# A change to a kernel

A Trainium2 kernel in Tile for eight cores. Each change is traced through the code before it is run; then its result is given, and at the end why.

## The inputs

From the reference program:

~~~python
kernel_name = 'mk_adaln_ffn_d2_seqx_r8_3965dc'
~~~

The reference program's inputs, by name, type and shape, before any split over the cores:

~~~text
x: bfloat16 [8, 128, 128]
cond_8: bfloat16 [8, 8]
L0_cond_W_base: bfloat16 [128, 128]
L0_cond_b_base: bfloat16 [128]
L0_cond_As: bfloat16 [8, 16, 128]
L0_cond_Bs: bfloat16 [8, 128, 16]
L0_ffn_router_w: bfloat16 [8, 128]
L0_ffn_w1: bfloat16 [8, 512, 128]
L0_ffn_b1: bfloat16 [8, 512]
L0_ffn_w2: bfloat16 [8, 128, 512]
L0_ffn_b2: bfloat16 [8, 128]
L1_cond_W_up: bfloat16 [8, 256, 128]
L1_cond_b_up: bfloat16 [8, 256]
L1_cond_W_gate: bfloat16 [8, 256, 128]
L1_cond_b_gate: bfloat16 [8, 256]
L1_cond_W_down: bfloat16 [8, 128, 256]
L1_cond_b_down: bfloat16 [8, 128]
L1_ffn_Wg: bfloat16 [128, 8]
L1_ffn_W1: bfloat16 [8, 128, 512]
L1_ffn_b1: bfloat16 [8, 512]
L1_ffn_W2: bfloat16 [8, 512, 128]
L1_ffn_b2: bfloat16 [8, 128]
~~~

## The kernel

This version passes the check below.

~~~python
import concourse.bass as bass
from concourse import mybir
from concourse.masks import make_identity
A = mybir.ActivationFunctionType
O = mybir.AluOpType
BF = mybir.dt.bfloat16
F32 = mybir.dt.float32
ALL8 = ("core_a", "core_b", "hbm")
GROUPS = [list(range(8))]
def input_shard_spec():
    return {"x": (ALL8, None, None), "cond_8": (ALL8, None)}
def kernel(tc, ins, outs):
    nc = tc.nc
    out = outs[0]
    ins = {k: v[tuple(slice(None) for _ in v.shape)] for k, v in ins.items()}
    with tc.sbuf_pool(name="sb", bufs=1) as P:
        def sb(name, shape, dt=BF):
            return P.tile(shape, dt, name=name)
        x_tc = sb("x_tc", [128, 128])
        wbase = sb("wbase", [128, 128])
        as_n = sb("as_n", [128, 128])
        bs_n = sb("bs_n", [128, 8, 16])
        w_er = sb("w_er", [128, 1])
        condr = sb("condr", [1, 8])
        bbase = sb("bbase", [1, 128])
        rw_n = sb("rw_n", [8, 128])
        b1r = sb("b1r", [8, 512])
        b2r = sb("b2r", [8, 128])
        w1n = [sb(f"w1n{e}", [128, 4, 128]) for e in range(8)]
        w2n = [sb(f"w2n{e}", [128, 512]) for e in range(8)]
        wu_n = sb("wu_n", [128, 2, 128])
        wg_n = sb("wg_n", [128, 2, 128])
        wd_n = sb("wd_n", [128, 256])
        bu_r = sb("bu_r", [1, 256])
        bg_r = sb("bg_r", [1, 256])
        bd_r = sb("bd_r", [1, 128])
        wgs = sb("wgs", [128, 8])
        B1r = sb("B1r", [8, 512])
        B2r = sb("B2r", [8, 128])
        W1 = [sb(f"W1_{q}", [128, 2, 512]) for q in range(4)]
        W2 = [sb(f"W2_{q}", [128, 2, 4, 128]) for q in range(4)]
        nc.sync.dma_start(out=condr[:], in_=ins["cond_8"])
        nc.scalar.dma_start(out=bs_n[:], in_=ins["L0_cond_Bs"].rearrange("e o r -> o e r"))
        nc.sync.dma_start(out=x_tc[:], in_=ins["x"][0])
        nc.scalar.dma_start(out=wbase[:], in_=ins["L0_cond_W_base"])
        nc.sync.dma_start(out=as_n[:], in_=ins["L0_cond_As"].rearrange("e r c -> (e r) c"))
        nc.gpsimd.dma_start(out=w_er[:], in_=ins["cond_8"][0].unsqueeze(1).to_broadcast([8, 16]))
        nc.gpsimd.dma_start(out=bbase[:], in_=ins["L0_cond_b_base"].unsqueeze(0))
        nc.gpsimd.dma_start(out=rw_n[:], in_=ins["L0_ffn_router_w"])
        nc.gpsimd.dma_start(out=b1r[:], in_=ins["L0_ffn_b1"])
        nc.gpsimd.dma_start(out=b2r[:], in_=ins["L0_ffn_b2"])
        for e in range(8):
            nc.sync.dma_start(out=w1n[e][:], in_=ins["L0_ffn_w1"][e].rearrange("(p j) c -> p j c", j=4))
            nc.sync.dma_start(out=w2n[e][:], in_=ins["L0_ffn_w2"][e])
        cmax = sb("cmax", [1, 8], F32)
        cidx = sb("cidx", [1, 8], mybir.dt.uint32)
        nc.vector.max(cmax[:], condr[:])
        nc.vector.max_index(cidx[:], cmax[:], condr[:])
        ei = nc.sync.value_load(cidx[0:1, 0:1], min_val=0, max_val=7)
        nc.sync.dma_start(out=wu_n[:], in_=ins["L1_cond_W_up"][bass.ds(ei, 1)].rearrange("a (p j) d -> p (a j) d", j=2))
        nc.sync.dma_start(out=wg_n[:], in_=ins["L1_cond_W_gate"][bass.ds(ei, 1)].rearrange("a (p j) d -> p (a j) d", j=2))
        nc.sync.dma_start(out=wd_n[:], in_=ins["L1_cond_W_down"][bass.ds(ei, 1)].rearrange("a d h -> d (a h)"))
        nc.sync.dma_start(out=bu_r[:], in_=ins["L1_cond_b_up"][bass.ds(ei, 1)])
        nc.sync.dma_start(out=bg_r[:], in_=ins["L1_cond_b_gate"][bass.ds(ei, 1)])
        nc.sync.dma_start(out=bd_r[:], in_=ins["L1_cond_b_down"][bass.ds(ei, 1)])
        nc.sync.dma_start(out=wgs[:], in_=ins["L1_ffn_Wg"])
        nc.sync.dma_start(out=B1r[:], in_=ins["L1_ffn_b1"])
        nc.sync.dma_start(out=B2r[:], in_=ins["L1_ffn_b2"])
        for q in range(4):
            nc.sync.dma_start(out=W1[q][:], in_=ins["L1_ffn_W1"][2 * q:2 * q + 2].rearrange("e h f -> h e f"))
            nc.sync.dma_start(out=W2[q][:], in_=ins["L1_ffn_W2"][2 * q:2 * q + 2].rearrange("e (p j) h -> p e j h", j=4))
        idf = sb("idf", [128, 128], F32)
        idb = sb("idb", [128, 128])
        sel = sb("sel", [40, 8, 128])
        ones = sb("ones", [1, 128])
        LT = sb("LT", [128, 128])
        wdg = sb("wdg", [128, 2, 40], F32)
        wgd = sb("wgd", [128, 40])
        make_identity(nc, idf[:])
        nc.vector.tensor_copy(idb[:], idf[:])
        nc.vector.memset(ones[:], 1.0)
        nc.vector.memset(sel[:], 0.0)
        nc.vector.tensor_copy(sel[0:8], idf[0:8, 0:8].unsqueeze(2).to_broadcast([8, 8, 128]))
        nc.vector.tensor_copy(sel[32:40], idf[32:40, 32:40].unsqueeze(2).to_broadcast([8, 8, 128]))
        nc.gpsimd.memset(LT[:], 0.0)
        nc.gpsimd.memset(wdg[:], 0.0)
        nc.gpsimd.memset(wgd[:], 0.0)
        bsT = sb("bsT", [128, 128])
        weh = sb("weh", [128, 128])
        wel = sb("wel", [128, 128])
        xT = sb("xT", [128, 128])
        xch = sb("xch", [128, 128])
        xcl = sb("xcl", [128, 128])
        rwT = sb("rwT", [128, 8])
        b1c = sb("b1c", [128, 4, 8], F32)
        wT = [sb(f"wT{e}", [128, 8, 128]) for e in range(8)]
        acc = sb("acc", [128, 128], F32)
        g = sb("g", [128, 8], F32)
        gb = sb("gb", [128, 8])
        gT = sb("gT", [8, 128])
        x1h = sb("x1h", [128, 128])
        x1l = sb("x1l", [128, 128])
        wuT = sb("wuT", [128, 6, 128])
        bdc = sb("bdc", [128, 1])
        with tc.psum_pool(name="p0", bufs=2) as Q, tc.sbuf_pool(name="s0", bufs=2) as S:
            pt = Q.tile([128, 1024], BF, name="pt", tag="tp")
            nc.tensor.transpose(pt[:, 0:128], bs_n[:].rearrange("o e r -> o (e r)"), idb[:])
            nc.tensor.transpose(pt[:, 128:256], x_tc[:], idb[:])
            nc.tensor.transpose(pt[:, 256:264], rw_n[:], idb[0:8, 0:8])
            for j in range(4):
                nc.tensor.transpose(pt[:, 264 + 8 * j:272 + 8 * j], b1r[:, j::4], idb[0:8, 0:8])
            nc.vector.tensor_scalar(bsT[:], pt[:, 0:128], w_er[:, 0:1], 2.0, O.mult, O.mult)
            nc.vector.tensor_copy(xT[:], pt[:, 128:256])
            nc.vector.tensor_copy(rwT[:], pt[:, 256:264])
            nc.vector.tensor_copy(b1c[:], pt[:, 264:296].rearrange("p (j e) -> p j e", j=4))
            pw = Q.tile([128, 128], F32, name="pw", tag="sm")
            nc.tensor.matmul(pw[:], lhsT=wbase[:], rhs=idb[:], start=True, stop=False)
            nc.tensor.matmul(pw[:], lhsT=as_n[:], rhs=bsT[:], start=False, stop=True)
            nc.scalar.activation(weh[:], pw[:], A.Copy)
            nc.vector.tensor_tensor(wel[:], pw[:], weh[:], O.subtract)
            px = Q.tile([128, 128], F32, name="px", tag="sm")
            nc.tensor.matmul(px[:], lhsT=bbase[:], rhs=ones[:], start=True, stop=False)
            nc.tensor.matmul(px[:], lhsT=weh[:], rhs=xT[:], start=False, stop=False)
            nc.tensor.matmul(px[:], lhsT=wel[:], rhs=xT[:], start=False, stop=True)
            nc.scalar.activation(xch[:], px[:], A.Copy)
            nc.vector.tensor_tensor(xcl[:], px[:], xch[:], O.subtract)
            pl = Q.tile([128, 8], F32, name="pl", tag="sm")
            nc.tensor.matmul(pl[:], lhsT=xch[:], rhs=rwT[:], start=True, stop=False)
            nc.tensor.matmul(pl[:], lhsT=xcl[:], rhs=rwT[:], start=False, stop=True)
            lg = sb("lg", [128, 8], F32)
            m8 = sb("m8", [128, 8], F32)
            th = sb("th", [128, 8], F32)
            ee = sb("ee", [128, 8], F32)
            zz = sb("zz", [128, 4], F32)
            nc.vector.tensor_copy(lg[:], pl[:])
            nc.vector.max(m8[:], lg[:])
            nc.vector.tensor_scalar(ee[:], lg[:], m8[:, 0:1], None, O.subtract)
            nc.scalar.activation(th[:], ee[:], A.Tanh, scale=0.5)
            nc.vector.tensor_scalar(ee[:], th[:], -1.0, 1.0, O.mult, O.add)
            nc.vector.reciprocal(ee[:], ee[:])
            nc.vector.scalar_tensor_tensor(ee[:], th[:], 1.0, ee[:], O.add, O.mult, accum_out=zz[:, 0:1])
            nc.vector.scalar_tensor_tensor(ee[:], lg[:], m8[:, 1:2], ee[:], O.is_ge, O.mult, accum_out=zz[:, 1:2])
            nc.vector.scalar_tensor_tensor(zz[:, 2:3], zz[:, 0:1], 1e-9, zz[:, 1:2], O.mult, O.add)
            nc.vector.reciprocal(zz[:, 3:4], zz[:, 2:3])
            nc.vector.tensor_scalar(g[:], ee[:], zz[:, 3:4], None, O.mult)
            nc.vector.tensor_copy(gb[:], g[:])
            pg = Q.tile([8, 128], BF, name="pg", tag="sm")
            nc.tensor.transpose(pg[:], gb[:], idb[:])
            nc.vector.tensor_copy(gT[:], pg[:])
            pa = Q.tile([128, 128], F32, name="pa", tag="sm")
            nc.tensor.matmul(pa[:], lhsT=idb[:], rhs=x_tc[:], start=True, stop=False)
            nc.tensor.matmul(pa[:], lhsT=gT[:], rhs=b2r[:], start=False, stop=True)
            nc.scalar.activation(acc[:], pa[:], A.Copy)
            def transp(e):
                t = Q.tile([128, 8, 128], BF, name="t", tag="tp")
                for j in range(4):
                    nc.tensor.transpose(t[:, j], w1n[e][:, j], idb[:])
                for j in range(4):
                    nc.tensor.transpose(t[:, 4 + j], w2n[e][:, j::4], idb[:])
                nc.vector.tensor_copy(wT[e][:], t[:])
            hts = {}
            def up(e):
                u = Q.tile([128, 4, 128], F32, name="u", tag="up")
                h = S.tile([128, 4, 128], BF, name="h", tag="h")
                for j in range(4):
                    nc.tensor.matmul(u[:, j], lhsT=wT[e][:, j], rhs=xch[:], start=True, stop=True)
                for j in range(4):
                    nc.scalar.activation(h[:, j], u[:, j], A.Relu, bias=b1c[:, j, e:e + 1])
                hts[e] = h
            def down(e):
                y = Q.tile([128, 128], F32, name="y", tag="y")
                h = hts[e]
                for j in range(4):
                    nc.tensor.matmul(y[:], lhsT=h[:, j], rhs=wT[e][:, 4 + j], start=(j == 0), stop=(j == 3))
                nc.vector.scalar_tensor_tensor(acc[:], y[:], g[:, e:e + 1], acc[:], O.mult, O.add)
            transp(0)
            transp(1)
            up(0)
            for e in range(8):
                if e + 2 < 8:
                    transp(e + 2)
                if e + 1 < 8:
                    up(e + 1)
                down(e)
                if e == 5:
                    t = Q.tile([128, 8, 128], BF, name="t", tag="tp")
                    for j in range(2):
                        nc.tensor.transpose(t[:, j], wu_n[:, j], idb[:])
                        nc.tensor.transpose(t[:, 2 + j], wg_n[:, j], idb[:])
                        nc.tensor.transpose(t[:, 4 + j], wd_n[:, j::2], idb[:])
                    nc.vector.tensor_copy(wuT[:], t[:, 0:6])
                    pd = Q.tile([128, 3, 8], F32, name="pd", tag="sm")
                    for j in range(2):
                        nc.tensor.matmul(pd[:, j], lhsT=wd_n[:, j::2], rhs=wgs[:], start=True, stop=True)
                    nc.tensor.matmul(pd[:, 2, 0:1], lhsT=bd_r[:], rhs=ones[:, 0:1], start=True, stop=True)
                    nc.vector.tensor_copy(wdg[:, :, 0:8], pd[:, 0:2])
                    nc.vector.tensor_copy(wdg[:, :, 32:40], pd[:, 0:2])
                    nc.vector.tensor_copy(bdc[:], pd[:, 2, 0:1])
                    nc.vector.tensor_copy(wgd[:, 0:8], wgs[:])
                    nc.vector.tensor_copy(wgd[:, 32:40], wgs[:])
            px1 = Q.tile([128, 128], F32, name="px1", tag="sm")
            nc.tensor.transpose(px1[:], acc[:], idf[:])
            nc.scalar.activation(x1h[:], px1[:], A.Copy)
            nc.vector.tensor_tensor(x1l[:], px1[:], x1h[:], O.subtract)
        sil = sb("sil", [128, 2, 128], F32)
        hid = sb("hid", [128, 2, 128], F32)
        hidb = sb("hidb", [128, 2, 128])
        xc1 = sb("xc1", [128, 128])
        LA = sb("LA", [64, 8, 128])
        sc = sb("sc", [128, 8], F32)
        nsc = sb("nsc", [128, 8], F32)
        G = sb("G", [128, 8], F32)
        cnt = sb("cnt", [128, 8], F32)
        gm = sb("gm", [128, 8], F32)
        ob = sb("ob", [128, 128])
        every = sb("every", [128, 8, 128])
        with tc.psum_pool(name="p1", bufs=2) as Q, tc.sbuf_pool(name="s1", bufs=2) as S:
            pu = Q.tile([128, 2, 512], F32, name="pu", tag="rk")
            pgt = Q.tile([128, 2, 512], F32, name="pgt", tag="rk")
            for j in range(2):
                nc.tensor.matmul(pu[:, j, 0:128], lhsT=bu_r[:, j::2], rhs=ones[:], start=True, stop=False)
                nc.tensor.matmul(pgt[:, j, 0:128], lhsT=bg_r[:, j::2], rhs=ones[:], start=True, stop=False)
            for src, last in ((x1h, False), (x1l, True)):
                for j in range(2):
                    nc.tensor.matmul(pu[:, j, 0:128], lhsT=wuT[:, j], rhs=src[:], start=False, stop=last)
                for j in range(2):
                    nc.tensor.matmul(pgt[:, j, 0:128], lhsT=wuT[:, 2 + j], rhs=src[:], start=False, stop=last)
            nc.scalar.activation(sil[:], pu[:, :, 0:128], A.Silu)
            nc.vector.tensor_tensor(hid[:], sil[:], pgt[:, :, 0:128], O.mult)
            nc.scalar.activation(hidb[:], hid[:], A.Copy)
            ps = Q.tile([40, 128], F32, name="ps", tag="up")
            nc.tensor.matmul(ps[:], lhsT=wgd[:], rhs=bdc[:, 0:1].to_broadcast([128, 128]), start=True, stop=False)
            for j in range(2):
                nc.tensor.matmul(ps[:], lhsT=wdg[:, j], rhs=hid[:, j], start=False, stop=(j == 1))
            pc = Q.tile([128, 128], F32, name="pc", tag="up")
            nc.tensor.matmul(pc[:], lhsT=bd_r[:], rhs=ones[:], start=True, stop=False)
            for j in range(2):
                nc.tensor.matmul(pc[:], lhsT=wuT[:, 4 + j], rhs=hidb[:, j], start=False, stop=(j == 1))
            nc.vector.tensor_copy(LT[0:40], ps[:])
            nc.vector.tensor_tensor(LT[32:40], ps[32:40], LT[32:40], O.subtract)
            with tc.collective(replica_groups=GROUPS, shared_outs=[LA[:]], sems=1) as cc:
                (recv,) = cc.sems
                cc.remote_dma_broadcast_einops(LA[:], LT[0:64], remote_sem=recv, repeat="R p f -> S p R f")
                cc.wait_inc(recv, 16, acquire=[LA[:]])
            nc.scalar.activation(xc1[:], pc[:], A.Copy)
            po = Q.tile([128, 8], F32, name="po", tag="up")
            nc.tensor.matmul(po[:], lhsT=LT[0:40], rhs=sel[:, :, 0], start=True, stop=True)
            nc.vector.tensor_copy(sc[:], po[:])
            nc.vector.tensor_scalar(nsc[:], po[:], -1.0, None, O.mult)
            nc.scalar.activation(G[:], sc[:], A.Tanh, scale=0.5)
            nc.vector.tensor_scalar(G[:], G[:], 0.5, 0.5, O.mult, O.add)
            ys = [Q.tile([128, 4, 128], F32, name=f"ys{i}", tag="y") for i in range(2)]
            hs = {}
            def up1(e):
                u = Q.tile([128, 4, 128], F32, name="u1", tag="up")
                h = S.tile([128, 4, 128], BF, name="h1", tag="h")
                w = W1[e // 2][:, e % 2]
                for j in range(4):
                    nc.tensor.matmul(u[:, j], lhsT=B1r[:, j::4], rhs=sel[0:8, e], start=True, stop=False)
                    nc.tensor.matmul(u[:, j], lhsT=w[:, j::4], rhs=xc1[:], start=False, stop=True)
                nc.scalar.activation(h[:], u[:], A.Gelu)
                hs[e] = h
            def down1(e):
                y = ys[e // 4][:, e % 4]
                w = W2[e // 2][:, e % 2]
                nc.tensor.matmul(y, lhsT=sel[0:8, e], rhs=B2r[:], start=True, stop=False)
                for j in range(4):
                    nc.tensor.matmul(y, lhsT=hs[e][:, j], rhs=w[:, j], start=False, stop=(j == 3))
            for e in range(8):
                up1(e)
                if e:
                    down1(e - 1)
            down1(7)
            for n, e in enumerate(range(8)):
                r = Q.tile([128, 2, 512], F32, name="r", tag="rk")
                for k in range(2):
                    nc.tensor.matmul(r[:, k], lhsT=sel[:, e], rhs=LA[0:40, 4 * k:4 * k + 4].rearrange("p r t -> p (r t)"), start=True, stop=True)
                junk = S.tile([128, 2, 512], BF, name="junk", tag="junk")
                if e % 2 == 0:
                    nc.vector.tensor_scalar(junk[:], r[:], sc[:, e:e + 1], 0.0, O.is_gt, O.add, accum_out=cnt[:, e:e + 1])
                    nc.vector.scalar_tensor_tensor(gm[:, e:e + 1], cnt[:, e:e + 1], 255.5, G[:, e:e + 1], O.is_lt, O.mult)
                else:
                    nc.scalar.activation(junk[:], r[:], A.Sign, bias=nsc[:, e:e + 1], accum_out=cnt[:, e:e + 1])
                    nc.vector.scalar_tensor_tensor(gm[:, e:e + 1], cnt[:, e:e + 1], -512.0, G[:, e:e + 1], O.is_lt, O.mult)
                dst = ob if n == 7 else acc
                nc.vector.scalar_tensor_tensor(dst[:], ys[e // 4][:, e % 4], gm[:, e:e + 1], acc[:], O.mult, O.add)
            with tc.collective(replica_groups=GROUPS, shared_outs=[every[:]], sems=1) as cc:
                (recv,) = cc.sems
                cc.remote_dma_broadcast_einops(every[:], ob[:], remote_sem=recv, repeat="R p f -> S p R f")
                cc.wait_inc(recv, 16, acquire=[every[:]])
            nc.sync.dma_start(out=out.rearrange("r p f -> p r f"), in_=every[:])
~~~

## The check

Each version is built for the chip and then run in the instruction-level simulator with its race detector on. The run must end, and the outputs must be finite and agree with the reference within bounds. A version can fail by a data race, a semaphore race, a deadlock, NaN or inf, wrong values, a read of memory that it has not written, or a refusal by the build. The simulator fills memory that was never written with NaN and refuses most reads of bytes that still belong to an earlier tile. Tile gives a tile its slot at its first write; tiles of one tag take their slots in the order in which the code first writes them, while other ready work may be reordered; a deadlock over slots is found when the kernel is built.

## Change 1, to the kernel above

~~~diff
--- before.py
+++ after.py
@@ -3,6 +3,7 @@
 from concourse.masks import make_identity
 A = mybir.ActivationFunctionType
 O = mybir.AluOpType
+E = mybir.EngineType
 BF = mybir.dt.bfloat16
 F32 = mybir.dt.float32
 ALL8 = ("core_a", "core_b", "hbm")
@@ -13,78 +14,40 @@
     nc = tc.nc
     out = outs[0]
     ins = {k: v[tuple(slice(None) for _ in v.shape)] for k, v in ins.items()}
-    with tc.sbuf_pool(name="sb", bufs=1) as P:
+    with tc.sbuf_pool(name="sb", bufs=1) as P, tc.psum_pool(name="ps", bufs=1) as Q:
         def sb(name, shape, dt=BF):
             return P.tile(shape, dt, name=name)
+        def ps(name, shape, bank, dt=F32):
+            return Q.tile(shape, dt, name=name, offset=2048 * bank)
         x_tc = sb("x_tc", [128, 128])
         wbase = sb("wbase", [128, 128])
         as_n = sb("as_n", [128, 128])
         bs_n = sb("bs_n", [128, 8, 16])
         w_er = sb("w_er", [128, 1])
         condr = sb("condr", [1, 8])
-        bbase = sb("bbase", [1, 128])
-        rw_n = sb("rw_n", [8, 128])
-        b1r = sb("b1r", [8, 512])
-        b2r = sb("b2r", [8, 128])
+        padA = sb("padA", [128, 896])
+        rw_n, b1r, b2r, bbase = padA[:, 0:128], padA[:, 128:640], padA[:, 640:768], padA[:, 768:896]
+        padB = sb("padB", [128, 1280])
+        B1r, B2r, bd_r = padB[:, 0:512], padB[:, 512:640], padB[:, 640:768]
+        bu_r, bg_r = padB[:, 768:1024], padB[:, 1024:1280]
         w1n = [sb(f"w1n{e}", [128, 4, 128]) for e in range(8)]
         w2n = [sb(f"w2n{e}", [128, 512]) for e in range(8)]
         wu_n = sb("wu_n", [128, 2, 128])
         wg_n = sb("wg_n", [128, 2, 128])
         wd_n = sb("wd_n", [128, 256])
-        bu_r = sb("bu_r", [1, 256])
-        bg_r = sb("bg_r", [1, 256])
-        bd_r = sb("bd_r", [1, 128])
         wgs = sb("wgs", [128, 8])
-        B1r = sb("B1r", [8, 512])
-        B2r = sb("B2r", [8, 128])
         W1 = [sb(f"W1_{q}", [128, 2, 512]) for q in range(4)]
         W2 = [sb(f"W2_{q}", [128, 2, 4, 128]) for q in range(4)]
-        nc.sync.dma_start(out=condr[:], in_=ins["cond_8"])
-        nc.scalar.dma_start(out=bs_n[:], in_=ins["L0_cond_Bs"].rearrange("e o r -> o e r"))
-        nc.sync.dma_start(out=x_tc[:], in_=ins["x"][0])
-        nc.scalar.dma_start(out=wbase[:], in_=ins["L0_cond_W_base"])
-        nc.sync.dma_start(out=as_n[:], in_=ins["L0_cond_As"].rearrange("e r c -> (e r) c"))
-        nc.gpsimd.dma_start(out=w_er[:], in_=ins["cond_8"][0].unsqueeze(1).to_broadcast([8, 16]))
-        nc.gpsimd.dma_start(out=bbase[:], in_=ins["L0_cond_b_base"].unsqueeze(0))
-        nc.gpsimd.dma_start(out=rw_n[:], in_=ins["L0_ffn_router_w"])
-        nc.gpsimd.dma_start(out=b1r[:], in_=ins["L0_ffn_b1"])
-        nc.gpsimd.dma_start(out=b2r[:], in_=ins["L0_ffn_b2"])
-        for e in range(8):
-            nc.sync.dma_start(out=w1n[e][:], in_=ins["L0_ffn_w1"][e].rearrange("(p j) c -> p j c", j=4))
-            nc.sync.dma_start(out=w2n[e][:], in_=ins["L0_ffn_w2"][e])
-        cmax = sb("cmax", [1, 8], F32)
-        cidx = sb("cidx", [1, 8], mybir.dt.uint32)
-        nc.vector.max(cmax[:], condr[:])
-        nc.vector.max_index(cidx[:], cmax[:], condr[:])
-        ei = nc.sync.value_load(cidx[0:1, 0:1], min_val=0, max_val=7)
-        nc.sync.dma_start(out=wu_n[:], in_=ins["L1_cond_W_up"][bass.ds(ei, 1)].rearrange("a (p j) d -> p (a j) d", j=2))
-        nc.sync.dma_start(out=wg_n[:], in_=ins["L1_cond_W_gate"][bass.ds(ei, 1)].rearrange("a (p j) d -> p (a j) d", j=2))
-        nc.sync.dma_start(out=wd_n[:], in_=ins["L1_cond_W_down"][bass.ds(ei, 1)].rearrange("a d h -> d (a h)"))
-        nc.sync.dma_start(out=bu_r[:], in_=ins["L1_cond_b_up"][bass.ds(ei, 1)])
-        nc.sync.dma_start(out=bg_r[:], in_=ins["L1_cond_b_gate"][bass.ds(ei, 1)])
-        nc.sync.dma_start(out=bd_r[:], in_=ins["L1_cond_b_down"][bass.ds(ei, 1)])
-        nc.sync.dma_start(out=wgs[:], in_=ins["L1_ffn_Wg"])
-        nc.sync.dma_start(out=B1r[:], in_=ins["L1_ffn_b1"])
-        nc.sync.dma_start(out=B2r[:], in_=ins["L1_ffn_b2"])
-        for q in range(4):
-            nc.sync.dma_start(out=W1[q][:], in_=ins["L1_ffn_W1"][2 * q:2 * q + 2].rearrange("e h f -> h e f"))
-            nc.sync.dma_start(out=W2[q][:], in_=ins["L1_ffn_W2"][2 * q:2 * q + 2].rearrange("e (p j) h -> p e j h", j=4))
         idf = sb("idf", [128, 128], F32)
         idb = sb("idb", [128, 128])
-        sel = sb("sel", [40, 8, 128])
-        ones = sb("ones", [1, 128])
+        sel = sb("sel", [128, 8, 128])
+        ones = sb("ones", [128, 128])
         LT = sb("LT", [128, 128])
-        wdg = sb("wdg", [128, 2, 40], F32)
-        wgd = sb("wgd", [128, 40])
-        make_identity(nc, idf[:])
-        nc.vector.tensor_copy(idb[:], idf[:])
-        nc.vector.memset(ones[:], 1.0)
-        nc.vector.memset(sel[:], 0.0)
-        nc.vector.tensor_copy(sel[0:8], idf[0:8, 0:8].unsqueeze(2).to_broadcast([8, 8, 128]))
-        nc.vector.tensor_copy(sel[32:40], idf[32:40, 32:40].unsqueeze(2).to_broadcast([8, 8, 128]))
-        nc.gpsimd.memset(LT[:], 0.0)
-        nc.gpsimd.memset(wdg[:], 0.0)
-        nc.gpsimd.memset(wgd[:], 0.0)
+        LA = sb("LA", [128, 8, 128])
+        wdg = sb("wdg", [128, 2, 128], F32)
+        wgd = sb("wgd", [128, 128])
+        gbp = sb("gbp", [128, 128])
+        warm = sb("warm", [128, 128])
         bsT = sb("bsT", [128, 128])
         weh = sb("weh", [128, 128])
         wel = sb("wel", [128, 128])
@@ -96,196 +59,304 @@
         wT = [sb(f"wT{e}", [128, 8, 128]) for e in range(8)]
         acc = sb("acc", [128, 128], F32)
         g = sb("g", [128, 8], F32)
-        gb = sb("gb", [128, 8])
-        gT = sb("gT", [8, 128])
+        gT = sb("gT", [128, 128])
         x1h = sb("x1h", [128, 128])
         x1l = sb("x1l", [128, 128])
         wuT = sb("wuT", [128, 6, 128])
         bdc = sb("bdc", [128, 1])
-        with tc.psum_pool(name="p0", bufs=2) as Q, tc.sbuf_pool(name="s0", bufs=2) as S:
-            pt = Q.tile([128, 1024], BF, name="pt", tag="tp")
+        hb = [sb(f"h{i}", [128, 4, 128]) for i in range(2)]
+        cmax = sb("cmax", [1, 8], F32)
+        cidx = sb("cidx", [1, 8], mybir.dt.uint32)
+        lg = sb("lg", [128, 8], F32)
+        m8 = sb("m8", [128, 8], F32)
+        th = sb("th", [128, 8], F32)
+        ee = sb("ee", [128, 8], F32)
+        zz = sb("zz", [128, 4], F32)
+        sil = sb("sil", [128, 2, 128], F32)
+        hid = sb("hid", [128, 2, 128], F32)
+        hidb = sb("hidb", [128, 2, 128])
+        xc1 = sb("xc1", [128, 128])
+        sc = sb("sc", [128, 8], F32)
+        nsc = sb("nsc", [128, 8], F32)
+        G = sb("G", [128, 8], F32)
+        cnt = sb("cnt", [128, 8, 2], F32)
+        cn2 = sb("cn2", [128, 8], F32)
+        gm = sb("gm", [128, 8], F32)
+        ob = sb("ob", [128, 128])
+        every = sb("every", [128, 8, 128])
+        jv = [sb(f"jv{i}", [128, 512]) for i in range(2)]
+        ja = [sb(f"ja{i}", [128, 512]) for i in range(2)]
+        dummy_bank = [None]
+        def dummies(n, bank):
+            if n:
+                d = ps("dum", [128, 128], bank)
+                for _ in range(n):
+                    nc.tensor.matmul(d[:], lhsT=warm[:], rhs=warm[:], start=True, stop=True)
+        with tc.manual_schedule():
+            nc.vector.memset(warm[:], 0.0)
+            nc.vector.memset(padA[:].bitcast(F32), 0.0)
+            make_identity(nc, idf[:])
+            nc.vector.memset(ones[:].bitcast(F32), 0.0)
+            nc.vector.memset(ones[0:1], 1.0)
+            nc.scalar.preload_act_table_set("silu_and_others")
+            nc.sync.dma_start(out=x_tc[:], in_=ins["x"][0])
+            nc.scalar.dma_start(out=bs_n[:], in_=ins["L0_cond_Bs"].rearrange("e o r -> o e r"))
+            nc.sync.dma_start(out=wbase[:], in_=ins["L0_cond_W_base"])
+            nc.scalar.dma_start(out=w_er[:], in_=ins["cond_8"][0].unsqueeze(1).to_broadcast([8, 16]))
+            nc.sync.dma_start(out=as_n[:], in_=ins["L0_cond_As"].rearrange("e r c -> (e r) c"))
+            nc.scalar.dma_start(out=condr[:], in_=ins["cond_8"])
+            nc.gpsimd.dma_start(out=rw_n[0:8], in_=ins["L0_ffn_router_w"])
+            nc.gpsimd.dma_start(out=b1r[0:8], in_=ins["L0_ffn_b1"])
+            nc.gpsimd.dma_start(out=bbase[0:1], in_=ins["L0_cond_b_base"].unsqueeze(0))
+            nc.gpsimd.dma_start(out=b2r[0:8], in_=ins["L0_ffn_b2"])
+            for e in range(8):
+                nc.sync.dma_start(out=w1n[e][:], in_=ins["L0_ffn_w1"][e].rearrange("(p j) c -> p j c", j=4))
+                nc.sync.dma_start(out=w2n[e][:], in_=ins["L0_ffn_w2"][e])
+            ei = nc.sync.value_load(cidx[0:1, 0:1], min_val=0, max_val=7)
+            nc.sync.dma_start(out=wu_n[:], in_=ins["L1_cond_W_up"][bass.ds(ei, 1)].rearrange("a (p j) d -> p (a j) d", j=2))
+            nc.sync.dma_start(out=wg_n[:], in_=ins["L1_cond_W_gate"][bass.ds(ei, 1)].rearrange("a (p j) d -> p (a j) d", j=2))
+            nc.sync.dma_start(out=wd_n[:], in_=ins["L1_cond_W_down"][bass.ds(ei, 1)].rearrange("a d h -> d (a h)"))
+            nc.sync.dma_start(out=wgs[:], in_=ins["L1_ffn_Wg"])
+            nc.sync.dma_start(out=bu_r[0:1], in_=ins["L1_cond_b_up"][bass.ds(ei, 1)])
+            nc.sync.dma_start(out=bg_r[0:1], in_=ins["L1_cond_b_gate"][bass.ds(ei, 1)])
+            nc.sync.dma_start(out=bd_r[0:1], in_=ins["L1_cond_b_down"][bass.ds(ei, 1)])
+            nc.sync.dma_start(out=B1r[0:8], in_=ins["L1_ffn_b1"])
+            nc.sync.dma_start(out=B2r[0:8], in_=ins["L1_ffn_b2"])
+            for q in range(4):
+                nc.sync.dma_start(out=W1[q][:], in_=ins["L1_ffn_W1"][2 * q:2 * q + 2].rearrange("e h f -> h e f"))
+                nc.sync.dma_start(out=W2[q][:], in_=ins["L1_ffn_W2"][2 * q:2 * q + 2].rearrange("e (p j) h -> p e j h", j=4))
+            nc.gpsimd.memset(padB[:].bitcast(F32), 0.0)
+            nc.gpsimd.memset(gbp[:].bitcast(F32), 0.0)
+            nc.gpsimd.memset(LT[:].bitcast(F32), 0.0)
+            nc.gpsimd.memset(LA[64:128].bitcast(F32), 0.0)
+            nc.gpsimd.memset(wdg[:], 0.0)
+            nc.gpsimd.memset(wgd[:].bitcast(F32), 0.0)
+            nc.gpsimd.memset(sel[:].bitcast(F32), 0.0)
+            nc.gpsimd.tensor_copy(sel[0:8], idf[0:8, 0:8].unsqueeze(2).to_broadcast([8, 8, 128]))
+            nc.gpsimd.tensor_copy(sel[32:40], idf[32:40, 32:40].unsqueeze(2).to_broadcast([8, 8, 128]))
+            nc.gpsimd.tensor_copy(wgd[:, 0:8], wgs[:])
+            nc.gpsimd.tensor_copy(wgd[:, 32:40], wgs[:])
+            dummies(24, 5)
+            nc.vector.tensor_copy(idb[:], idf[:])
+            nc.vector.max(cmax[:], condr[:])
+            nc.vector.max_index(cidx[:], cmax[:], condr[:])
+            pt = ps("pt", [128, 1024], 0, BF)
+            nc.tensor.transpose(pt[:, 128:256], x_tc[:], idb[:])
             nc.tensor.transpose(pt[:, 0:128], bs_n[:].rearrange("o e r -> o (e r)"), idb[:])
-            nc.tensor.transpose(pt[:, 128:256], x_tc[:], idb[:])
-            nc.tensor.transpose(pt[:, 256:264], rw_n[:], idb[0:8, 0:8])
-            for j in range(4):
-                nc.tensor.transpose(pt[:, 264 + 8 * j:272 + 8 * j], b1r[:, j::4], idb[0:8, 0:8])
             nc.vector.tensor_scalar(bsT[:], pt[:, 0:128], w_er[:, 0:1], 2.0, O.mult, O.mult)
             nc.vector.tensor_copy(xT[:], pt[:, 128:256])
-            nc.vector.tensor_copy(rwT[:], pt[:, 256:264])
-            nc.vector.tensor_copy(b1c[:], pt[:, 264:296].rearrange("p (j e) -> p j e", j=4))
-            pw = Q.tile([128, 128], F32, name="pw", tag="sm")
+            pw = ps("pw", [128, 128], 6)
             nc.tensor.matmul(pw[:], lhsT=wbase[:], rhs=idb[:], start=True, stop=False)
+            dummies(2, 5)
             nc.tensor.matmul(pw[:], lhsT=as_n[:], rhs=bsT[:], start=False, stop=True)
+            pr = ps("pr", [128, 40], 4, BF)
+            nc.tensor.transpose(pr[:, 0:8], rw_n, idb[:, 0:8])
+            for j in range(4):
+                nc.tensor.transpose(pr[:, 8 + 8 * j:16 + 8 * j], b1r[:, j::4], idb[:, 0:8])
             nc.scalar.activation(weh[:], pw[:], A.Copy)
             nc.vector.tensor_tensor(wel[:], pw[:], weh[:], O.subtract)
-            px = Q.tile([128, 128], F32, name="px", tag="sm")
-            nc.tensor.matmul(px[:], lhsT=bbase[:], rhs=ones[:], start=True, stop=False)
+            nc.vector.tensor_copy(rwT[:], pr[:, 0:8])
+            nc.vector.tensor_copy(b1c[:], pr[:, 8:40].rearrange("p (j e) -> p j e", j=4))
+            def transp(e):
+                t = ps(f"t{e}", [128, 8, 128], e % 2, BF)
+                for j in range(4):
+                    nc.tensor.transpose(t[:, j], w1n[e][:, j], idb[:])
+                for j in range(4):
+                    nc.tensor.transpose(t[:, 4 + j], w2n[e][:, j::4], idb[:])
+                nc.vector.tensor_copy(wT[e][:], t[:])
+            def up(e):
+                u = ps(f"u{e}", [128, 4, 128], 2 + e % 2)
+                h = hb[e % 2]
+                for j in range(4):
+                    nc.tensor.matmul(u[:, j], lhsT=wT[e][:, j], rhs=xch[:], start=True, stop=True)
+                for j in range(4):
+                    if e == 7 and j % 2 == 1:
+                        nc.vector.tensor_scalar(h[:, j], u[:, j], b1c[:, j, e:e + 1], 0.0, O.add, O.max)
+                    else:
+                        nc.scalar.activation(h[:, j], u[:, j], A.Relu, bias=b1c[:, j, e:e + 1])
+            def down(e):
+                y = ps(f"y{e}", [128, 128], 4 + e % 2)
+                h = hb[e % 2]
+                for j in range(4):
+                    nc.tensor.matmul(y[:], lhsT=h[:, j], rhs=wT[e][:, 4 + j], start=(j == 0), stop=(j == 3))
+                return y
+            def comb(e, y):
+                nc.vector.scalar_tensor_tensor(acc[:], y[:], g[:, e:e + 1], acc[:], O.mult, O.add)
+            px = ps("px", [128, 128], 7)
+            nc.tensor.matmul(px[:], lhsT=bbase, rhs=ones[:], start=True, stop=False)
             nc.tensor.matmul(px[:], lhsT=weh[:], rhs=xT[:], start=False, stop=False)
             nc.tensor.matmul(px[:], lhsT=wel[:], rhs=xT[:], start=False, stop=True)
             nc.scalar.activation(xch[:], px[:], A.Copy)
             nc.vector.tensor_tensor(xcl[:], px[:], xch[:], O.subtract)
-            pl = Q.tile([128, 8], F32, name="pl", tag="sm")
+            transp(0)
+            pl = ps("pl", [128, 8], 6)
             nc.tensor.matmul(pl[:], lhsT=xch[:], rhs=rwT[:], start=True, stop=False)
             nc.tensor.matmul(pl[:], lhsT=xcl[:], rhs=rwT[:], start=False, stop=True)
-            lg = sb("lg", [128, 8], F32)
-            m8 = sb("m8", [128, 8], F32)
-            th = sb("th", [128, 8], F32)
-            ee = sb("ee", [128, 8], F32)
-            zz = sb("zz", [128, 4], F32)
             nc.vector.tensor_copy(lg[:], pl[:])
             nc.vector.max(m8[:], lg[:])
             nc.vector.tensor_scalar(ee[:], lg[:], m8[:, 0:1], None, O.subtract)
             nc.scalar.activation(th[:], ee[:], A.Tanh, scale=0.5)
+            transp(1)
+            up(0)
             nc.vector.tensor_scalar(ee[:], th[:], -1.0, 1.0, O.mult, O.add)
             nc.vector.reciprocal(ee[:], ee[:])
             nc.vector.scalar_tensor_tensor(ee[:], th[:], 1.0, ee[:], O.add, O.mult, accum_out=zz[:, 0:1])
             nc.vector.scalar_tensor_tensor(ee[:], lg[:], m8[:, 1:2], ee[:], O.is_ge, O.mult, accum_out=zz[:, 1:2])
+            transp(2)
             nc.vector.scalar_tensor_tensor(zz[:, 2:3], zz[:, 0:1], 1e-9, zz[:, 1:2], O.mult, O.add)
             nc.vector.reciprocal(zz[:, 3:4], zz[:, 2:3])
             nc.vector.tensor_scalar(g[:], ee[:], zz[:, 3:4], None, O.mult)
-            nc.vector.tensor_copy(gb[:], g[:])
-            pg = Q.tile([8, 128], BF, name="pg", tag="sm")
-            nc.tensor.transpose(pg[:], gb[:], idb[:])
+            nc.vector.tensor_scalar(gbp[:, 0:8], ee[:], zz[:, 3:4], None, O.mult)
+            up(1)
+            ys = {0: down(0)}
+            transp(3)
+            pg = ps("pg", [128, 128], 6, BF)
+            nc.tensor.transpose(pg[:], gbp[:], idb[:])
             nc.vector.tensor_copy(gT[:], pg[:])
-            pa = Q.tile([128, 128], F32, name="pa", tag="sm")
+            pa = ps("pa", [128, 128], 7)
             nc.tensor.matmul(pa[:], lhsT=idb[:], rhs=x_tc[:], start=True, stop=False)
-            nc.tensor.matmul(pa[:], lhsT=gT[:], rhs=b2r[:], start=False, stop=True)
-            nc.scalar.activation(acc[:], pa[:], A.Copy)
-            def transp(e):
-                t = Q.tile([128, 8, 128], BF, name="t", tag="tp")
-                for j in range(4):
-                    nc.tensor.transpose(t[:, j], w1n[e][:, j], idb[:])
-                for j in range(4):
-                    nc.tensor.transpose(t[:, 4 + j], w2n[e][:, j::4], idb[:])
-                nc.vector.tensor_copy(wT[e][:], t[:])
-            hts = {}
-            def up(e):
-                u = Q.tile([128, 4, 128], F32, name="u", tag="up")
-                h = S.tile([128, 4, 128], BF, name="h", tag="h")
-                for j in range(4):
-                    nc.tensor.matmul(u[:, j], lhsT=wT[e][:, j], rhs=xch[:], start=True, stop=True)
-                for j in range(4):
-                    nc.scalar.activation(h[:, j], u[:, j], A.Relu, bias=b1c[:, j, e:e + 1])
-                hts[e] = h
-            def down(e):
-                y = Q.tile([128, 128], F32, name="y", tag="y")
-                h = hts[e]
-                for j in range(4):
-                    nc.tensor.matmul(y[:], lhsT=h[:, j], rhs=wT[e][:, 4 + j], start=(j == 0), stop=(j == 3))
-                nc.vector.scalar_tensor_tensor(acc[:], y[:], g[:, e:e + 1], acc[:], O.mult, O.add)
-            transp(0)
-            transp(1)
-            up(0)
-            for e in range(8):
-                if e + 2 < 8:
-                    transp(e + 2)
-                if e + 1 < 8:
-                    up(e + 1)
-                down(e)
+            up(2)
+            nc.tensor.matmul(pa[:], lhsT=gT[:], rhs=b2r, start=False, stop=True)
+            nc.vector.tensor_copy(acc[:], pa[:])
+            for e in range(1, 8):
+                if e + 3 < 8:
+                    transp(e + 3)
+                comb(e - 1, ys[e - 1])
                 if e == 5:
-                    t = Q.tile([128, 8, 128], BF, name="t", tag="tp")
+                    t = ps("tc1", [128, 6, 128], 0, BF)
                     for j in range(2):
                         nc.tensor.transpose(t[:, j], wu_n[:, j], idb[:])
                         nc.tensor.transpose(t[:, 2 + j], wg_n[:, j], idb[:])
                         nc.tensor.transpose(t[:, 4 + j], wd_n[:, j::2], idb[:])
-                    nc.vector.tensor_copy(wuT[:], t[:, 0:6])
-                    pd = Q.tile([128, 3, 8], F32, name="pd", tag="sm")
+                    nc.vector.tensor_copy(wuT[:], t[:])
+                    pd = ps("pd", [128, 3, 8], 6)
                     for j in range(2):
                         nc.tensor.matmul(pd[:, j], lhsT=wd_n[:, j::2], rhs=wgs[:], start=True, stop=True)
-                    nc.tensor.matmul(pd[:, 2, 0:1], lhsT=bd_r[:], rhs=ones[:, 0:1], start=True, stop=True)
+                    nc.tensor.matmul(pd[:, 2, 0:1], lhsT=bd_r, rhs=ones[:, 0:1], start=True, stop=True)
                     nc.vector.tensor_copy(wdg[:, :, 0:8], pd[:, 0:2])
                     nc.vector.tensor_copy(wdg[:, :, 32:40], pd[:, 0:2])
                     nc.vector.tensor_copy(bdc[:], pd[:, 2, 0:1])
-                    nc.vector.tensor_copy(wgd[:, 0:8], wgs[:])
-                    nc.vector.tensor_copy(wgd[:, 32:40], wgs[:])
-            px1 = Q.tile([128, 128], F32, name="px1", tag="sm")
+                if e + 2 < 8:
+                    up(e + 2)
+                ys[e] = down(e)
+            pu = ps("pu", [128, 2, 512], 0)
+            pgt = ps("pgt", [128, 2, 512], 2)
+            for j in range(2):
+                nc.tensor.matmul(pu[:, j, 0:128], lhsT=bu_r[:, j::2], rhs=ones[:], start=True, stop=False)
+                nc.tensor.matmul(pgt[:, j, 0:128], lhsT=bg_r[:, j::2], rhs=ones[:], start=True, stop=False)
+            comb(7, ys[7])
+            px1 = ps("px1", [128, 128], 6)
+            dummies(4, 7)
             nc.tensor.transpose(px1[:], acc[:], idf[:])
             nc.scalar.activation(x1h[:], px1[:], A.Copy)
             nc.vector.tensor_tensor(x1l[:], px1[:], x1h[:], O.subtract)
-        sil = sb("sil", [128, 2, 128], F32)
-        hid = sb("hid", [128, 2, 128], F32)
-        hidb = sb("hidb", [128, 2, 128])
-        xc1 = sb("xc1", [128, 128])
-        LA = sb("LA", [64, 8, 128])
-        sc = sb("sc", [128, 8], F32)
-        nsc = sb("nsc", [128, 8], F32)
-        G = sb("G", [128, 8], F32)
-        cnt = sb("cnt", [128, 8], F32)
-        gm = sb("gm", [128, 8], F32)
-        ob = sb("ob", [128, 128])
-        every = sb("every", [128, 8, 128])
-        with tc.psum_pool(name="p1", bufs=2) as Q, tc.sbuf_pool(name="s1", bufs=2) as S:
-            pu = Q.tile([128, 2, 512], F32, name="pu", tag="rk")
-            pgt = Q.tile([128, 2, 512], F32, name="pgt", tag="rk")
-            for j in range(2):
-                nc.tensor.matmul(pu[:, j, 0:128], lhsT=bu_r[:, j::2], rhs=ones[:], start=True, stop=False)
-                nc.tensor.matmul(pgt[:, j, 0:128], lhsT=bg_r[:, j::2], rhs=ones[:], start=True, stop=False)
+            dummies(5, 7)
             for src, last in ((x1h, False), (x1l, True)):
                 for j in range(2):
                     nc.tensor.matmul(pu[:, j, 0:128], lhsT=wuT[:, j], rhs=src[:], start=False, stop=last)
                 for j in range(2):
                     nc.tensor.matmul(pgt[:, j, 0:128], lhsT=wuT[:, 2 + j], rhs=src[:], start=False, stop=last)
             nc.scalar.activation(sil[:], pu[:, :, 0:128], A.Silu)
+            nc.scalar.preload_act_table_set("gelu_and_others")
             nc.vector.tensor_tensor(hid[:], sil[:], pgt[:, :, 0:128], O.mult)
-            nc.scalar.activation(hidb[:], hid[:], A.Copy)
-            ps = Q.tile([40, 128], F32, name="ps", tag="up")
-            nc.tensor.matmul(ps[:], lhsT=wgd[:], rhs=bdc[:, 0:1].to_broadcast([128, 128]), start=True, stop=False)
+            nc.vector.tensor_copy(hidb[:], hid[:])
+            pS = ps("pS", [128, 128], 4)
+            nc.tensor.matmul(pS[:], lhsT=wgd[:], rhs=bdc[:, 0:1].to_broadcast([128, 128]), start=True, stop=False)
+            pc = ps("pc", [128, 128], 5)
+            nc.tensor.matmul(pc[:], lhsT=bd_r, rhs=ones[:], start=True, stop=False)
+            dummies(9, 7)
             for j in range(2):
-                nc.tensor.matmul(ps[:], lhsT=wdg[:, j], rhs=hid[:, j], start=False, stop=(j == 1))
-            pc = Q.tile([128, 128], F32, name="pc", tag="up")
-            nc.tensor.matmul(pc[:], lhsT=bd_r[:], rhs=ones[:], start=True, stop=False)
+                nc.tensor.matmul(pS[:], lhsT=wdg[:, j], rhs=hid[:, j], start=False, stop=(j == 1))
             for j in range(2):
                 nc.tensor.matmul(pc[:], lhsT=wuT[:, 4 + j], rhs=hidb[:, j], start=False, stop=(j == 1))
-            nc.vector.tensor_copy(LT[0:40], ps[:])
-            nc.vector.tensor_tensor(LT[32:40], ps[32:40], LT[32:40], O.subtract)
-            with tc.collective(replica_groups=GROUPS, shared_outs=[LA[:]], sems=1) as cc:
+            nc.vector.tensor_copy(LT[0:40], pS[0:40])
+            nc.vector.tensor_tensor(LT[32:40], pS[32:40], LT[32:40], O.subtract)
+            with tc.collective(replica_groups=GROUPS, shared_outs=[LA[0:64]], sems=1) as cc:
                 (recv,) = cc.sems
-                cc.remote_dma_broadcast_einops(LA[:], LT[0:64], remote_sem=recv, repeat="R p f -> S p R f")
-                cc.wait_inc(recv, 16, acquire=[LA[:]])
+                cc.remote_dma_broadcast_einops(LA[0:64], LT[0:64], remote_sem=recv, repeat="R p f -> S p R f")
+                cc.wait_inc(recv, 16, acquire=[LA[0:64]])
             nc.scalar.activation(xc1[:], pc[:], A.Copy)
-            po = Q.tile([128, 8], F32, name="po", tag="up")
-            nc.tensor.matmul(po[:], lhsT=LT[0:40], rhs=sel[:, :, 0], start=True, stop=True)
+            po = ps("po", [128, 8], 7)
+            dummies(4, 6)
+            nc.tensor.matmul(po[:], lhsT=LT[:], rhs=sel[:, :, 0], start=True, stop=True)
             nc.vector.tensor_copy(sc[:], po[:])
             nc.vector.tensor_scalar(nsc[:], po[:], -1.0, None, O.mult)
             nc.scalar.activation(G[:], sc[:], A.Tanh, scale=0.5)
             nc.vector.tensor_scalar(G[:], G[:], 0.5, 0.5, O.mult, O.add)
-            ys = [Q.tile([128, 4, 128], F32, name=f"ys{i}", tag="y") for i in range(2)]
-            hs = {}
+            yb = [ps(f"yb{i}", [128, 4, 128], 6 + i) for i in range(2)]
             def up1(e):
-                u = Q.tile([128, 4, 128], F32, name="u1", tag="up")
-                h = S.tile([128, 4, 128], BF, name="h1", tag="h")
+                u = ps(f"v{e}", [128, 4, 128], 4 + e % 2)
                 w = W1[e // 2][:, e % 2]
                 for j in range(4):
-                    nc.tensor.matmul(u[:, j], lhsT=B1r[:, j::4], rhs=sel[0:8, e], start=True, stop=False)
+                    nc.tensor.matmul(u[:, j], lhsT=B1r[:, j::4], rhs=sel[:, e] if False else selb[:, e], start=True, stop=False)
                     nc.tensor.matmul(u[:, j], lhsT=w[:, j::4], rhs=xc1[:], start=False, stop=True)
-                nc.scalar.activation(h[:], u[:], A.Gelu)
-                hs[e] = h
+                nc.scalar.activation(hb[e % 2][:], u[:], A.Gelu)
             def down1(e):
-                y = ys[e // 4][:, e % 4]
+                y = yb[e // 4][:, e % 4]
                 w = W2[e // 2][:, e % 2]
-                nc.tensor.matmul(y, lhsT=sel[0:8, e], rhs=B2r[:], start=True, stop=False)
-                for j in range(4):
-                    nc.tensor.matmul(y, lhsT=hs[e][:, j], rhs=w[:, j], start=False, stop=(j == 3))
-            for e in range(8):
+                nc.tensor.matmul(y, lhsT=selb[:, e], rhs=B2r, start=True, stop=False)
+                for j in range(4):
+                    nc.tensor.matmul(y, lhsT=hb[e % 2][:, j], rhs=w[:, j], start=False, stop=(j == 3))
+            def fill(e, k):
+                bank = (0 if e % 2 == 0 else 2) + k
+                r = ps(f"r{e}_{k}", [128, 512], bank)
+                nc.tensor.matmul(r[:], lhsT=sel[:, e], rhs=LA[:, 4 * k:4 * k + 4].rearrange("p r t -> p (r t)"), start=True, stop=True)
+                if e % 2 == 0:
+                    nc.vector.tensor_scalar(jv[k][:], r[:], sc[:, e:e + 1], 0.0, O.is_gt, O.add, accum_out=cnt[:, e, k:k + 1])
+                else:
+                    nc.scalar.activation(ja[k][:], r[:], A.Sign, bias=nsc[:, e:e + 1], accum_out=cnt[:, e, k:k + 1])
+            def mask(e):
+                thr = 255.5 if e % 2 == 0 else -512.0
+                nc.vector.tensor_tensor(cn2[:, e:e + 1], cnt[:, e, 0:1], cnt[:, e, 1:2], O.add)
+                nc.vector.scalar_tensor_tensor(gm[:, e:e + 1], cn2[:, e:e + 1], thr, G[:, e:e + 1], O.is_lt, O.mult)
+            def comb1(e, last=False):
+                nc.vector.scalar_tensor_tensor((ob if last else acc)[:], yb[e // 4][:, e % 4], gm[:, e:e + 1], acc[:], O.mult, O.add)
+            selb = sel
+            up1(0)
+            for e in range(1, 5):
                 up1(e)
-                if e:
-                    down1(e - 1)
+                down1(e - 1)
+            fill(0, 0)
+            fill(0, 1)
+            up1(5)
+            down1(4)
+            fill(2, 0)
+            fill(1, 0)
+            fill(2, 1)
+            fill(1, 1)
+            up1(6)
+            down1(5)
+            mask(0)
+            comb1(0)
+            fill(4, 0)
+            fill(3, 0)
+            fill(4, 1)
+            fill(3, 1)
+            mask(2)
+            comb1(2)
+            up1(7)
+            down1(6)
+            mask(1)
+            comb1(1)
             down1(7)
-            for n, e in enumerate(range(8)):
-                r = Q.tile([128, 2, 512], F32, name="r", tag="rk")
-                for k in range(2):
-                    nc.tensor.matmul(r[:, k], lhsT=sel[:, e], rhs=LA[0:40, 4 * k:4 * k + 4].rearrange("p r t -> p (r t)"), start=True, stop=True)
-                junk = S.tile([128, 2, 512], BF, name="junk", tag="junk")
-                if e % 2 == 0:
-                    nc.vector.tensor_scalar(junk[:], r[:], sc[:, e:e + 1], 0.0, O.is_gt, O.add, accum_out=cnt[:, e:e + 1])
-                    nc.vector.scalar_tensor_tensor(gm[:, e:e + 1], cnt[:, e:e + 1], 255.5, G[:, e:e + 1], O.is_lt, O.mult)
-                else:
-                    nc.scalar.activation(junk[:], r[:], A.Sign, bias=nsc[:, e:e + 1], accum_out=cnt[:, e:e + 1])
-                    nc.vector.scalar_tensor_tensor(gm[:, e:e + 1], cnt[:, e:e + 1], -512.0, G[:, e:e + 1], O.is_lt, O.mult)
-                dst = ob if n == 7 else acc
-                nc.vector.scalar_tensor_tensor(dst[:], ys[e // 4][:, e % 4], gm[:, e:e + 1], acc[:], O.mult, O.add)
+            fill(6, 0)
+            fill(5, 0)
+            fill(6, 1)
+            fill(5, 1)
+            mask(4)
+            comb1(4)
+            mask(3)
+            comb1(3)
+            fill(7, 0)
+            fill(7, 1)
+            mask(6)
+            comb1(6)
+            mask(5)
+            comb1(5)
+            mask(7)
+            comb1(7, last=True)
             with tc.collective(replica_groups=GROUPS, shared_outs=[every[:]], sems=1) as cc:
                 (recv,) = cc.sems
-                cc.remote_dma_broadcast_einops(every[:], ob[:], remote_sem=recv, repeat="R p f -> S p R f")
+                cc.remote_dma_broadcast_einops(every[:], ob[:], remote_sem=recv, repeat="R (a b) f -> S (R a) (b f)", sizes=dict(a=16, b=8)) if False else cc.remote_dma_broadcast_einops(every[:], ob[:], remote_sem=recv, repeat="R p f -> S p R f")
                 cc.wait_inc(recv, 16, acquire=[every[:]])
             nc.sync.dma_start(out=out.rearrange("r p f -> p r f"), in_=every[:])
~~~

### Trace

1. Hunks in diff order.
 - Imports: adds `E`, an engine alias that no printed line uses.
 - Pools: one PSUM pool with `bufs=1`, and a helper `ps` that fixes `offset=2048 * bank`.
 - Small operands: `rw_n, b1r, b2r, bbase` become column views of `padA`, and `B1r, B2r, bd_r, bu_r, bg_r` views of `padB`, all on 128 partitions.
 - Tiles: `sel`, `ones`, `LA`, `wdg`, `wgd`, `gbp` and `gT` grow to 128 partitions or columns. `h` becomes the fixed pair `hb`, and `cnt` becomes [128, 8, 2].
 - Schedule: everything moves under `tc.manual_schedule()`, the preamble is regrouped by queue, and dummy matmuls and table preloads are added.
 - Layer 0 loop: `transp` runs three experts ahead, `up` two ahead, and `comb` is split from `down`.
 - Layer 1: rank filling is split per bank through `fill`, `mask` and `comb1`. The final gather is equivalent, since its `if False` arm is dead.

2. Who fills `padA` before use? `nc.vector.memset(padA[:].bitcast(F32), 0.0)` comes first, then DMAs write `rw_n[0:8]`, `b1r[0:8]`, `bbase[0:1]` and `b2r[0:8]`. The views span columns 0 to 896, the whole tile. Each DMA follows the memset in traced order, so the write-after-write edge runs memset to DMA. The padding rows read by `nc.tensor.transpose(pr[:, 0:8], rw_n, idb[:, 0:8])` are zero. Output [128, 8] equals `in.T @ identity` with a [128, 8] identity. Whether the builder objects to a non-square identity is not printed.

3. `ones` is zeroed through a float view, then `ones[0:1]` is set to 1. With `bbase` rows 1 to 127 zero, the px bias product stays right.

4. Who writes `cidx` before `ei = nc.sync.value_load(cidx[0:1, 0:1], min_val=0, max_val=7)`? Previously the order was `nc.vector.max(cmax...)`, `nc.vector.max_index(cidx...)`, then `value_load`. Now `value_load` follows the w1n/w2n loads. The only write, `nc.vector.max_index(cidx[:], cmax[:], condr[:])`, stands later, after `dummies(24, 5)` and the `idb` copy. No earlier line names `cidx`.

5. Could the dependency machinery still order it correctly? Dependencies come from the access history of instructions as traced: a read is tied to writes already recorded. At the `value_load` the history of `cidx` is empty, so no read-after-write edge exists. The later `max_index` gets only a write-after-read edge, making it wait for the load. The sync queue therefore reaches the load after its 18 earlier DMA issues and reads four bytes that nobody has written. The tile has not even had its first write, hence no slot. The inside of `manual_schedule` is not printed, but its name promises the written order, which does not rescue this line. The load feeds the six `bass.ds(ei, 1)` DMAs.

6. `padB` order: the sync DMAs write `bu_r[0:1]`, `bg_r[0:1]`, `bd_r[0:1]`, `B1r[0:8]` and `B2r[0:8]`; afterwards comes `nc.gpsimd.memset(padB[:].bitcast(F32), 0.0)`. The memset covers all 1280 columns on 128 partitions. In traced order it waits for those DMAs and then erases them. Every layer-1 bias reads as zero. That is a second, finite fault, later than step 5.

7. gpsimd block: `sel` is zeroed, then rows 0:8 and 32:40 are copied from `idf`, written earlier by `make_identity`. `wgd` columns come from `wgs`, loaded by an earlier line. Both read SBUF only, so the no-PSUM rule for GpSimd is met.

8. Layer 0 buffers, `hb[e % 2]`. Before the loop: `up(0)` writes hb[0], `up(1)` writes hb[1], `down(0)` reads hb[0], `up(2)` writes hb[0]. Trip e=1: `up(e + 2)` is `up(3)`, writing hb[1], and then `ys[e] = down(e)` is `down(1)`, reading hb[1]. The hidden values are now those of expert 3, multiplied by the W2 of expert 1. Trip e=4: `up(6)` overwrites hb[0], then `down(4)` reads expert 6's values. Trip e=5: `up(7)` overwrites hb[1] before `down(5)`. Trips 6 and 7 have no `up` and are right. Tracking orders these accesses, so there is no race, but experts 1 to 5 are wrong: a third fault, finite.

9. PSUM banks in layer 0. `t{e}` alternates banks 0 and 1, `u{e}` 2 and 3, `y{e}` 4 and 5. y(e) replaces y(e-2), whose `comb(e-2)` ran in trip e-1; for e=2, `comb(0)` stood in trip 1. `tc1` on bank 0 follows `t6`, evacuated by its copy. `pd` on bank 6 follows `pg`, copied to `gT`. `pu` takes banks 0 and 1, `pgt` 2 and 3, after t7, tc1, u6 and u7 are read. No cyclic wait shows.

10. Dummies: `d` is never read and sits in banks 5, 7 or 6 at idle moments. `dummies(4, 6)` comes after `px1` was read by `x1h` and `x1l`. `dummies(9, 7)` precedes `po` on bank 7. The name `dum` recurs at different offsets in a `bufs=1` pool; the builder's view of that is not printed.

11. Layer 1. `LA[64:128]` is zeroed, `LA[0:64]` arrives from the collective, and `LT` rows 40 to 127 are zero, so the 128-row contractions with `sel` hold. `up1(e)` precedes only `down1(e-1)`, so two `hb` tiles suffice here, unlike step 8. `fill` uses banks 0 and 1 for even e, 2 and 3 for odd; `v{e}` uses 4 and 5, `yb` 6 and 7. Count halves are summed in `mask` against 255.5 or -512.0, the same thresholds over two 512-wide parts. `cnt` accumulates in F32.

12. Operands: `gbp[:, 0:8]` is written before `pg`, with its other columns zeroed. `e == 7` ReLU on VectorE uses add then max, which matches ReLU with a bias. Nothing here stops a build.

13. Weighing. Steps 6 and 8 give finite wrong results, met only at the final comparison. Step 5 comes early on every schedule: the index is read before any write of it. A builder complaint over a tile with no slot is possible, but the substance is the same unwritten read. The forecast is that the version fails at the `value_load` of `cidx`, as a read of memory that was never written.

Verdict before the run: it reads memory that it has not written, or goes out of bounds (chance of passing: 2 in 100).

### Result

The version read memory that it had not written, or went out of bounds.

~~~text
concourse.bass_interp.WorkerFailure: Worker process crashed during simulation: 1 (exit code 1), 2 (exit code 1), 3 (exit code 1), 4 (exit code 1), 5 (exit code 1), 6 (exit code 1), 7 (exit code 1)
Worker 1 raised RuntimeError: Attempt to read data for sbuf tensor cidx_172 (id: 78) accessed memory that's uninitialized
(The other workers' errors are in this exception's `raised`, and on stderr.)
~~~

## Trying a fix

Step 5 found it: the message's `cidx_172`, reported uninitialized by worker 1, is the tile that `value_load` reads before `max_index` writes it. Both `nc.vector` lines move above it. The faults of steps 6 and 8 are mended too: `padB` is cleared first, layer 0 rotates three `hb` tiles.

~~~diff
--- before.py
+++ after.py
@@ -65,5 +65,5 @@
         wuT = sb("wuT", [128, 6, 128])
         bdc = sb("bdc", [128, 1])
-        hb = [sb(f"h{i}", [128, 4, 128]) for i in range(2)]
+        hb = [sb(f"h{i}", [128, 4, 128]) for i in range(3)]
         cmax = sb("cmax", [1, 8], F32)
         cidx = sb("cidx", [1, 8], mybir.dt.uint32)
@@ -113,4 +113,7 @@
                 nc.sync.dma_start(out=w1n[e][:], in_=ins["L0_ffn_w1"][e].rearrange("(p j) c -> p j c", j=4))
                 nc.sync.dma_start(out=w2n[e][:], in_=ins["L0_ffn_w2"][e])
+            nc.gpsimd.memset(padB[:].bitcast(F32), 0.0)
+            nc.vector.max(cmax[:], condr[:])
+            nc.vector.max_index(cidx[:], cmax[:], condr[:])
             ei = nc.sync.value_load(cidx[0:1, 0:1], min_val=0, max_val=7)
             nc.sync.dma_start(out=wu_n[:], in_=ins["L1_cond_W_up"][bass.ds(ei, 1)].rearrange("a (p j) d -> p (a j) d", j=2))
@@ -126,5 +129,4 @@
                 nc.sync.dma_start(out=W1[q][:], in_=ins["L1_ffn_W1"][2 * q:2 * q + 2].rearrange("e h f -> h e f"))
                 nc.sync.dma_start(out=W2[q][:], in_=ins["L1_ffn_W2"][2 * q:2 * q + 2].rearrange("e (p j) h -> p e j h", j=4))
-            nc.gpsimd.memset(padB[:].bitcast(F32), 0.0)
             nc.gpsimd.memset(gbp[:].bitcast(F32), 0.0)
             nc.gpsimd.memset(LT[:].bitcast(F32), 0.0)
@@ -139,6 +141,4 @@
             dummies(24, 5)
             nc.vector.tensor_copy(idb[:], idf[:])
-            nc.vector.max(cmax[:], condr[:])
-            nc.vector.max_index(cidx[:], cmax[:], condr[:])
             pt = ps("pt", [128, 1024], 0, BF)
             nc.tensor.transpose(pt[:, 128:256], x_tc[:], idb[:])
@@ -167,5 +167,5 @@
             def up(e):
                 u = ps(f"u{e}", [128, 4, 128], 2 + e % 2)
-                h = hb[e % 2]
+                h = hb[e % 3]
                 for j in range(4):
                     nc.tensor.matmul(u[:, j], lhsT=wT[e][:, j], rhs=xch[:], start=True, stop=True)
@@ -177,5 +177,5 @@
             def down(e):
                 y = ps(f"y{e}", [128, 128], 4 + e % 2)
-                h = hb[e % 2]
+                h = hb[e % 3]
                 for j in range(4):
                     nc.tensor.matmul(y[:], lhsT=h[:, j], rhs=wT[e][:, 4 + j], start=(j == 0), stop=(j == 3))
~~~

The index is now written before its read, the bias DMAs land on a cleared `padB`, and experts e, e+1 and e+2 hold separate `hb` tiles. The third tile adds 1 KiB per partition. No wait closes a cycle: `condr` comes from the scalar queue. What remains is a fault that the early stop hid, such as the transposes against `idb[:, 0:8]` or the Pool copies into `sel[32:40]`, so a pass is likely but not sure. Chance of passing: 77 in 100.

The patched version passed the check.

The passing run confirms that the index is written before it is read and that the three mends together give results within bounds; the patched version was not run on a chip. The patch cures the fault and keeps the change, and `max` now stands ahead of the `idb` copy on VectorE. The `padB` and `hb` hunks were not tested alone. The Pool `memset` of `sel` and the copy into `sel[32:40]` may need a wait between them.

## Why change 1 failed

Tile draws an edge from a read to the writes traced before it, so the written order decides whether the sync queue waits for VectorE. The original kernel had `max_index` directly above `value_load`, which protected the index.

A chip would be harmed too: by the code, the register would take whatever bytes lie in that place, and all six `bass.ds(ei, 1)` loads, three of weights and three of biases, would take their expert from them.

The trace in hindsight. The forecast was right. Steps 4 and 5 decided it: the only write of `cidx` stands after the load. One count in step 5 is false: "its 18 earlier DMA issues". The sync queue holds x, wbase and as_n plus 16 for w1n and w2n, which makes 19. Step 4's "No earlier line names `cidx`" is also false as written: `cidx = sb("cidx", [1, 8], mybir.dt.uint32)` declares the tile earlier, and what holds is that no earlier line writes it.

Step 8 recounts correctly: experts 1 to 5 lose their hidden values. Steps 6 and 8 were not observed by themselves, since the failing run stopped earlier and the patched version mends both. Steps 2, 10 and 13 left builder behaviour open. The failure came during simulation, after the build, so the build accepted the [128, 8] identity of step 2 and the repeated `dum` of step 10, and it raised no complaint over the slot of `cidx`. The patched version, which keeps that identity and `dum`, gives values within bounds.

To carry over. When instructions are regrouped by queue, check for every moved read, register loads included, that its writer still stands earlier in the traced code; under Tile a read placed before its writer gets no wait on it.
